# Deeper adjacency prefetch ring in the propagate sweep, with ring slots released by transposes

A Trainium2 kernel in raw Bass, reviewed for correctness before it was run.

## The reference

~~~python
import numpy as np
import jax
import jax.numpy as jnp
def _softmax(x, axis=-1):
    return jax.nn.softmax(x, axis=axis)
def _gelu(x):
    return jax.nn.gelu(x, approximate=True)
def _silu(x):
    return jax.nn.silu(x)
def _sigmoid(x):
    return jax.nn.sigmoid(x)
def _layernorm(x, axis=-1, eps=1e-05):
    m = jnp.mean(x, axis=axis, keepdims=True)
    v = jnp.var(x, axis=axis, keepdims=True)
    return (x - m) / jnp.sqrt(v + eps)
def _scatter_add(tgt, idx, src, axis=0):
    return tgt.at[idx].add(src)
def _segment_sum(src, seg, n):
    return jax.ops.segment_sum(src, seg, n)
kernel_name = 'mk_adj_ffn_d2_adj_r2_4d3652'
def setup_inputs(seed: int=0):
    np.random.seed(seed)
    _w = jnp.asarray
    def _rec_inputs():
        import jax
        import jax.numpy as jnp
        _gk = jax.random.key(seed)
        x = -9.29e-06 + 0.01 * jax.random.normal(jax.random.fold_in(_gk, 1), (8192, 128), jnp.float32)
        _w = (1.0 + jnp.arange(8192, dtype=jnp.float32)) ** (-0.5)
        _w = _w / _w.mean()
        _pij = jnp.clip(0.000488281 * _w[:, None] * _w[None, :], 0.0, 1.0)
        _a = jax.random.uniform(jax.random.fold_in(_gk, 2), (8192, 8192)) < _pij
        _af = _a.astype(jnp.float32)
        adj = _af
        return (x, adj)
    x, adj = _rec_inputs()
    def _L0_gnn_setup():
        import jax, jax.numpy as jnp
        import numpy as np
        N = 2048
        IN_C = 128
        OUT_C = 128
        H = 4
        D = OUT_C // H
        C_CURV = 1.0
        EPS = 1e-15
        MAX_TANH_ARG = 1.0 - 1e-05
        NEG_INF = -1e+30
        def logmap0(x, c):
            sqrt_c = jnp.sqrt(c)
            xn = jnp.maximum(jnp.linalg.norm(x, axis=-1, keepdims=True), EPS)
            arg = jnp.minimum(sqrt_c * xn, MAX_TANH_ARG)
            return jnp.arctanh(arg) * x / (sqrt_c * xn)
        def expmap0(v, c):
            sqrt_c = jnp.sqrt(c)
            vn = jnp.maximum(jnp.linalg.norm(v, axis=-1, keepdims=True), EPS)
            return jnp.tanh(sqrt_c * vn) * v / (sqrt_c * vn)
        key = jax.random.key(seed)
        k_x, k_adj, k_w, k_al, k_ar = jax.random.split(key, 5)
        x = 0.01 * jax.random.normal(k_x, (N, IN_C), dtype=jnp.float32)
        adj = (jax.random.uniform(k_adj, (N, N)) < 0.004).astype(jnp.float32)
        lim_w = float(np.sqrt(6.0 / (IN_C + OUT_C)))
        W = jax.random.uniform(k_w, (OUT_C, IN_C), minval=-lim_w, maxval=lim_w, dtype=jnp.float32)
        lim_a = float(np.sqrt(6.0 / (H + D)))
        a_l = jax.random.uniform(k_al, (H, D), minval=-lim_a, maxval=lim_a, dtype=jnp.float32)
        a_r = jax.random.uniform(k_ar, (H, D), minval=-lim_a, maxval=lim_a, dtype=jnp.float32)
        bias = jnp.zeros((OUT_C,), dtype=jnp.float32)
        return {'x': x, 'adj': adj, 'W': W, 'a_l': a_l, 'a_r': a_r, 'bias': bias}
    _L0_gnn_all = _L0_gnn_setup()
    _L0_gnn_in = {k: v for k, v in _L0_gnn_all.items() if k in ('W', 'a_l', 'a_r', 'bias')}
    del _L0_gnn_all
    def _L0_ffn_setup():
        import jax, jax.numpy as jnp
        import numpy as np
        D_MODEL = 128
        D_STATE = 64
        D_CONV = 4
        EXPAND = 2
        HEADDIM = 64
        D_INNER = EXPAND * D_MODEL
        NHEADS = D_INNER // HEADDIM
        CONV_DIM = D_INNER + 2 * D_STATE
        D_IN_PROJ = 2 * D_INNER + 2 * D_STATE + NHEADS
        CHUNK = 128
        EPS = 1e-05
        def segsum(a):
            T = a.shape[-1]
            cs = jnp.cumsum(a, axis=-1)
            ss = cs[..., :, None] - cs[..., None, :]
            mask = jnp.tril(jnp.ones((T, T), dtype=bool))
            return jnp.where(mask, ss, -jnp.inf)
        def mamba2_block(x, W_in, conv_w, conv_b, dt_bias, A_log, D, norm_w, W_out, W_lin, b_lin):
            Bsz, L, _ = x.shape
            zxbcdt = x @ W_in
            z, xBC, dt = jnp.split(zxbcdt, [D_INNER, D_INNER + CONV_DIM], axis=-1)
            xp = jnp.pad(xBC, ((0, 0), (D_CONV - 1, 0), (0, 0)))
            conv = conv_b + sum((xp[:, k:k + L, :] * conv_w[:, k] for k in range(D_CONV)))
            xBC = jax.nn.silu(conv)
            xh, Bmat, Cmat = jnp.split(xBC, [D_INNER, D_INNER + D_STATE], axis=-1)
            dt = jax.nn.softplus(dt + dt_bias)
            A = -jnp.exp(A_log)
            nc = L // CHUNK
            xh = xh.reshape(Bsz, nc, CHUNK, NHEADS, HEADDIM)
            Bc = Bmat.reshape(Bsz, nc, CHUNK, D_STATE)
            Cc = Cmat.reshape(Bsz, nc, CHUNK, D_STATE)
            dtc = dt.reshape(Bsz, nc, CHUNK, NHEADS)
            dA = jnp.einsum('bclh,h->bhcl', dtc, A)
            A_cum = jnp.cumsum(dA, axis=-1)
            Lmat = jnp.exp(segsum(dA))
            xdt = xh * dtc[..., None]
            Y_diag = jnp.einsum('bcln,bcsn,bhcls,bcshp->bclhp', Cc, Bc, Lmat, xdt)
            decay_states = jnp.exp(A_cum[..., -1:] - A_cum)
            states = jnp.einsum('bcln,bhcl,bclhp->bchpn', Bc, decay_states, xdt)
            chunk_decay = jnp.exp(A_cum[..., -1])
            def step(h, inp):
                s, d = inp
                return (h * d[..., None, None] + s, h)
            _, prevs = jax.lax.scan(step, jnp.zeros_like(states[:, 0]), (jnp.moveaxis(states, 1, 0), jnp.moveaxis(chunk_decay, 2, 0)))
            prevs = jnp.moveaxis(prevs, 0, 1)
            Y_off = jnp.einsum('bcln,bchpn,bhcl->bclhp', Cc, prevs, jnp.exp(A_cum))
            Y = (Y_diag + Y_off + xh * D[:, None]).reshape(Bsz, L, D_INNER)
            Y = Y * jax.nn.silu(z)
            Y = Y * jax.lax.rsqrt(jnp.mean(Y * Y, axis=-1, keepdims=True) + EPS) * norm_w
            out = Y @ W_out
            return out @ W_lin + b_lin
        key = jax.random.key(seed)
        ks = jax.random.split(key, 12)
        B, L = (8, 2048)
        def gauss(k, shape, scale):
            return jax.random.normal(k, shape, dtype=jnp.float32) * scale
        return {'x': gauss(ks[0], (B, L, D_MODEL), 1.0), 'W_in': gauss(ks[1], (D_MODEL, D_IN_PROJ), D_MODEL ** (-0.5)), 'conv_w': gauss(ks[2], (CONV_DIM, D_CONV), 0.3), 'conv_b': gauss(ks[3], (CONV_DIM,), 0.1), 'dt_bias': jax.random.uniform(ks[4], (NHEADS,), minval=-4.0, maxval=-1.0), 'A_log': jnp.log(jax.random.uniform(ks[5], (NHEADS,), minval=1.0, maxval=16.0)), 'D': jnp.ones((NHEADS,), jnp.float32), 'norm_w': jnp.ones((D_INNER,), jnp.float32), 'W_out': gauss(ks[6], (D_INNER, D_MODEL), D_INNER ** (-0.5)), 'W_lin': gauss(ks[7], (D_MODEL, D_MODEL), D_MODEL ** (-0.5)), 'b_lin': jnp.zeros((D_MODEL,), jnp.float32)}
    _L0_ffn_all = _L0_ffn_setup()
    _L0_ffn_in = {k: v for k, v in _L0_ffn_all.items() if k in ('W_in', 'conv_w', 'conv_b', 'dt_bias', 'A_log', 'D', 'norm_w', 'W_out', 'W_lin', 'b_lin')}
    del _L0_ffn_all
    def _L1_gnn_setup():
        import jax, jax.numpy as jnp
        import numpy as np
        N = 5000
        F = 128
        key = jax.random.key(seed)
        k1, k2 = jax.random.split(key)
        x = jax.random.normal(k1, (N, F), dtype=jnp.float32)
        A = jax.random.uniform(k2, (N, N), dtype=jnp.float32)
        W = jnp.ones((F,), dtype=jnp.float32)
        return {'input': x, 'A': A, 'W': W}
    _L1_gnn_all = _L1_gnn_setup()
    _L1_gnn_in = {k: v for k, v in _L1_gnn_all.items() if k in ('W',)}
    del _L1_gnn_all
    def _L1_ffn_setup():
        import jax, jax.numpy as jnp
        import numpy as np
        N_EXPERTS = 8
        TOP_K = 2
        key = jax.random.key(seed)
        ks = jax.random.split(key, 5)
        B, T, C, E, H = (8, 1024, 128, 8, 341)
        scale = 1.0 / np.sqrt(C)
        return {'x': jax.random.normal(ks[0], (B, T, C), dtype=jnp.float32), 'router_w': jax.random.normal(ks[1], (E, C), dtype=jnp.float32) * scale, 'w1': jax.random.normal(ks[2], (E, H, C), dtype=jnp.float32) * scale, 'w2': jax.random.normal(ks[3], (E, C, H), dtype=jnp.float32) * (1.0 / np.sqrt(H)), 'w3': jax.random.normal(ks[4], (E, H, C), dtype=jnp.float32) * scale}
    _L1_ffn_all = _L1_ffn_setup()
    _L1_ffn_in = {k: v for k, v in _L1_ffn_all.items() if k in ('router_w', 'w1', 'w2', 'w3')}
    del _L1_ffn_all
    return {'x': x, 'adj': adj, 'L0_gnn_W': _L0_gnn_in['W'], 'L0_gnn_a_l': _L0_gnn_in['a_l'], 'L0_gnn_a_r': _L0_gnn_in['a_r'], 'L0_gnn_bias': _L0_gnn_in['bias'], 'L0_ffn_W_in': _L0_ffn_in['W_in'], 'L0_ffn_conv_w': _L0_ffn_in['conv_w'], 'L0_ffn_conv_b': _L0_ffn_in['conv_b'], 'L0_ffn_dt_bias': _L0_ffn_in['dt_bias'], 'L0_ffn_A_log': _L0_ffn_in['A_log'], 'L0_ffn_D': _L0_ffn_in['D'], 'L0_ffn_norm_w': _L0_ffn_in['norm_w'], 'L0_ffn_W_out': _L0_ffn_in['W_out'], 'L0_ffn_W_lin': _L0_ffn_in['W_lin'], 'L0_ffn_b_lin': _L0_ffn_in['b_lin'], 'L1_gnn_W': _L1_gnn_in['W'], 'L1_ffn_router_w': _L1_ffn_in['router_w'], 'L1_ffn_w1': _L1_ffn_in['w1'], 'L1_ffn_w2': _L1_ffn_in['w2'], 'L1_ffn_w3': _L1_ffn_in['w3']}
def reference(x, adj, L0_gnn_W, L0_gnn_a_l, L0_gnn_a_r, L0_gnn_bias, L0_ffn_W_in, L0_ffn_conv_w, L0_ffn_conv_b, L0_ffn_dt_bias, L0_ffn_A_log, L0_ffn_D, L0_ffn_norm_w, L0_ffn_W_out, L0_ffn_W_lin, L0_ffn_b_lin, L1_gnn_W, L1_ffn_router_w, L1_ffn_w1, L1_ffn_w2, L1_ffn_w3):
    import jax
    import jax.numpy as jnp
    def _L0_gnn_ref(x, adj, W, a_l, a_r, bias):
        import jax, jax.numpy as jnp
        import numpy as np
        N = 2048
        IN_C = 128
        OUT_C = 128
        H = 4
        D = OUT_C // H
        C_CURV = 1.0
        EPS = 1e-15
        MAX_TANH_ARG = 1.0 - 1e-05
        NEG_INF = -1e+30
        def logmap0(x, c):
            sqrt_c = jnp.sqrt(c)
            xn = jnp.maximum(jnp.linalg.norm(x, axis=-1, keepdims=True), EPS)
            arg = jnp.minimum(sqrt_c * xn, MAX_TANH_ARG)
            return jnp.arctanh(arg) * x / (sqrt_c * xn)
        def expmap0(v, c):
            sqrt_c = jnp.sqrt(c)
            vn = jnp.maximum(jnp.linalg.norm(v, axis=-1, keepdims=True), EPS)
            return jnp.tanh(sqrt_c * vn) * v / (sqrt_c * vn)
        n = x.shape[0]
        x_tan = logmap0(x, C_CURV)
        h = (x_tan @ W.T).reshape(n, H, D)
        e_l = jnp.einsum('nhd,hd->nh', h, a_l)
        e_r = jnp.einsum('nhd,hd->nh', h, a_r)
        logits = e_l[:, None, :] + e_r[None, :, :]
        logits = jax.nn.leaky_relu(logits, negative_slope=0.2)
        adj_hat = adj + jnp.eye(n, dtype=adj.dtype)
        mask = (adj_hat > 0)[:, :, None]
        logits = jnp.where(mask, logits, NEG_INF)
        attn = jax.nn.softmax(logits, axis=1)
        out = jnp.einsum('ijh,jhd->ihd', attn, h).reshape(n, -1)
        out = out + bias
        out = jax.nn.silu(out)
        return expmap0(out, C_CURV)
    def _L0_ffn_ref(x, W_in, conv_w, conv_b, dt_bias, A_log, D, norm_w, W_out, W_lin, b_lin):
        import jax, jax.numpy as jnp
        import numpy as np
        D_MODEL = 128
        D_STATE = 64
        D_CONV = 4
        EXPAND = 2
        HEADDIM = 64
        D_INNER = EXPAND * D_MODEL
        NHEADS = D_INNER // HEADDIM
        CONV_DIM = D_INNER + 2 * D_STATE
        D_IN_PROJ = 2 * D_INNER + 2 * D_STATE + NHEADS
        CHUNK = 128
        EPS = 1e-05
        def segsum(a):
            T = a.shape[-1]
            cs = jnp.cumsum(a, axis=-1)
            ss = cs[..., :, None] - cs[..., None, :]
            mask = jnp.tril(jnp.ones((T, T), dtype=bool))
            return jnp.where(mask, ss, -jnp.inf)
        def mamba2_block(x, W_in, conv_w, conv_b, dt_bias, A_log, D, norm_w, W_out, W_lin, b_lin):
            Bsz, L, _ = x.shape
            zxbcdt = x @ W_in
            z, xBC, dt = jnp.split(zxbcdt, [D_INNER, D_INNER + CONV_DIM], axis=-1)
            xp = jnp.pad(xBC, ((0, 0), (D_CONV - 1, 0), (0, 0)))
            conv = conv_b + sum((xp[:, k:k + L, :] * conv_w[:, k] for k in range(D_CONV)))
            xBC = jax.nn.silu(conv)
            xh, Bmat, Cmat = jnp.split(xBC, [D_INNER, D_INNER + D_STATE], axis=-1)
            dt = jax.nn.softplus(dt + dt_bias)
            A = -jnp.exp(A_log)
            nc = L // CHUNK
            xh = xh.reshape(Bsz, nc, CHUNK, NHEADS, HEADDIM)
            Bc = Bmat.reshape(Bsz, nc, CHUNK, D_STATE)
            Cc = Cmat.reshape(Bsz, nc, CHUNK, D_STATE)
            dtc = dt.reshape(Bsz, nc, CHUNK, NHEADS)
            dA = jnp.einsum('bclh,h->bhcl', dtc, A)
            A_cum = jnp.cumsum(dA, axis=-1)
            Lmat = jnp.exp(segsum(dA))
            xdt = xh * dtc[..., None]
            Y_diag = jnp.einsum('bcln,bcsn,bhcls,bcshp->bclhp', Cc, Bc, Lmat, xdt)
            decay_states = jnp.exp(A_cum[..., -1:] - A_cum)
            states = jnp.einsum('bcln,bhcl,bclhp->bchpn', Bc, decay_states, xdt)
            chunk_decay = jnp.exp(A_cum[..., -1])
            def step(h, inp):
                s, d = inp
                return (h * d[..., None, None] + s, h)
            _, prevs = jax.lax.scan(step, jnp.zeros_like(states[:, 0]), (jnp.moveaxis(states, 1, 0), jnp.moveaxis(chunk_decay, 2, 0)))
            prevs = jnp.moveaxis(prevs, 0, 1)
            Y_off = jnp.einsum('bcln,bchpn,bhcl->bclhp', Cc, prevs, jnp.exp(A_cum))
            Y = (Y_diag + Y_off + xh * D[:, None]).reshape(Bsz, L, D_INNER)
            Y = Y * jax.nn.silu(z)
            Y = Y * jax.lax.rsqrt(jnp.mean(Y * Y, axis=-1, keepdims=True) + EPS) * norm_w
            out = Y @ W_out
            return out @ W_lin + b_lin
        return mamba2_block(x, W_in, conv_w, conv_b, dt_bias, A_log, D, norm_w, W_out, W_lin, b_lin)
    def _L1_gnn_ref(input, A, W):
        import jax, jax.numpy as jnp
        import numpy as np
        N = 5000
        F = 128
        hidden = input * W
        return A @ hidden
    def _L1_ffn_ref(x, router_w, w1, w2, w3):
        import jax, jax.numpy as jnp
        import numpy as np
        N_EXPERTS = 8
        TOP_K = 2
        B, T, C = x.shape
        flat = x.reshape(-1, C)
        logits = flat @ router_w.T
        probs = jax.nn.softmax(logits, axis=-1)
        topk_probs, topk_idx = jax.lax.top_k(probs, TOP_K)
        topk_probs = topk_probs / (jnp.sum(topk_probs, axis=-1, keepdims=True) + 1e-09)
        onehot = jax.nn.one_hot(topk_idx, N_EXPERTS, dtype=flat.dtype)
        gates = jnp.einsum('nk,nke->ne', topk_probs, onehot)
        h1 = jnp.einsum('nc,ehc->neh', flat, w1)
        h3 = jnp.einsum('nc,ehc->neh', flat, w3)
        h = jax.nn.silu(h1) * h3
        y = jnp.einsum('neh,ech->nec', h, w2)
        out = jnp.einsum('ne,nec->nc', gates, y)
        return out.reshape(B, T, C)
    x = x + _L0_gnn_ref(_layernorm(x, axis=-1), adj, L0_gnn_W, L0_gnn_a_l, L0_gnn_a_r, L0_gnn_bias)
    x = x + _L0_ffn_ref(_layernorm(x, axis=-1)[None], L0_ffn_W_in, L0_ffn_conv_w, L0_ffn_conv_b, L0_ffn_dt_bias, L0_ffn_A_log, L0_ffn_D, L0_ffn_norm_w, L0_ffn_W_out, L0_ffn_W_lin, L0_ffn_b_lin)[0]
    x = x + _L1_gnn_ref(_layernorm(x, axis=-1), adj, L1_gnn_W)
    x = x + _L1_ffn_ref(_layernorm(x, axis=-1)[None], L1_ffn_router_w, L1_ffn_w1, L1_ffn_w2, L1_ffn_w3)[0]
    return x
_drawn_inputs = setup_inputs
def setup_inputs(seed=0):
    import zlib
    import numpy as np
    out = dict(_drawn_inputs(seed))
    spreads = {'L0_gnn_bias': (0.0, 0.1),
     'L0_ffn_D': (1.0, 0.2),
     'L0_ffn_norm_w': (1.0, 0.2),
     'L0_ffn_b_lin': (0.0, 0.1),
     'L1_gnn_W': (1.0, 0.2)}
    factors = {'L0_ffn_A_log': 4.401}
    for name, (base, spread) in spreads.items():
        noise = np.random.default_rng([zlib.crc32(name.encode()), seed]).standard_normal(out[name].shape)
        drawn = base * np.exp(spread * noise) if base else spread * noise
        out[name] = jnp.asarray(drawn.astype(out[name].dtype))
    for name, factor in factors.items():
        out[name] = (out[name] * factor).astype(out[name].dtype)
    return out
~~~

## The kernel before

This version passed the check below.

Parts that the change does not touch are left out, as marked.

~~~python
import concourse.bass as bass
from concourse import mybir
from contextlib import ExitStack
FP32 = mybir.dt.float32
BF16 = mybir.dt.bfloat16
UINT32 = mybir.dt.uint32
ALU = mybir.AluOpType
ACT = mybir.ActivationFunctionType
AX = mybir.AxisListType
P = 128
C = 128
TB = 4
BLK = P * TB
H = 4
D = C // H
DV = D + 1
LN_EPS = 1e-5
class Scope:
    def __init__(self, nc, ctx, name):
        self.nc, self.ctx, self.name = nc, ctx, name
    def sb(self, name, shape, dt=FP32):
        return self.ctx.enter_context(self.nc.sbuf_tensor(f"{self.name}_{name}", shape, dt))
    def ps(self, name, shape, dt=FP32):
        return self.ctx.enter_context(self.nc.psum_tensor(f"{self.name}_ps_{name}", shape, dt))
    def sem(self, name):
        return self.ctx.enter_context(self.nc.semaphore(f"{self.name}_{name}"))
# ... lines 27 to 44 left out
def attention_layer(nc, x, adj, W, W_T, a_l, a_r, left_t, values_d, sums_d):
    N = x.shape[0]
    NT, NB = N // P, N // BLK
    assert NB & (NB - 1) == 0
    CH = BLK
    JC = CH // P
    x_tiles = x.rearrange("(t p) c -> p t c", p=P)
    keep = ExitStack()
    with keep:
# ... lines 54 to 58 left out
        with ExitStack() as ctx:
# ... lines 60 to 120 left out
            with nc.Block() as block:
# ... lines 122 to 158 left out
                def _(act):
# ... lines 160 to 169 left out
                    with act.Fori(0, NB // 2) as pair:
                        for u in range(2):
                            act.wait_ge(t_ps, pair * 2 + (u + 1))
                            nc.scalar.activation(xt[:, u, :], ps_t[:, u, :], ACT.Copy).then_inc(xt_ready, 1)
                            act.wait_ge(proj_ps, pair * 2 + (u + 1))
# ... lines 175 to 261 left out
                def _(pe):
# ... lines 263 to 267 left out
                    with pe.Fori(0, NB // 2) as pair:
                        for u in range(2):
                            b = pair * 2 + u
                            pe.wait_ge(xn_ready, b + 1)
                            for i in range(TB):
                                op = nc.tensor.transpose(ps_t[:, u, i * P:(i + 1) * P], xn[:, u, i, :], ident[:, 0, :])
                            op.then_inc(t_ps, 1)
                            pe.wait_ge(xt_ready, b + 1)
                            pe.wait_ge(hid_ready, b)
# ... lines 277 to 289 left out
def attention_sweep(nc, N, adj, left_t, values_d, sums_d, right, scale01, ident, fold):
    NT = N // P
    WT = 8
    WB = WT * P
    NW = N // WB
    HALF = BLK
    ST = 2
    BT = 16
    NBODY = NT // BT
    LT = 2
    R = 4
    ONE = 0x38
    DVH = 3 * DV
    VW = 2 * DVH
# ... lines 304 to 306 left out
    with ExitStack() as ctx:
# ... lines 308 to 346 left out
        STEPS = BT // ST
        PER_PASS = NBODY * STEPS
        GROUPS = NT // 4
        LOG_NW = NW.bit_length() - 1
        DVE_STEP, DVE_TILE = 3, 1
        CHAINED = 6
# ... lines 353 to 368 left out
        with nc.Block() as block:
            @block.sync
            def _(sp):
                def load_adj(ib, group, u):
                    sp.wait_ge(adj_ready, ib * (GROUPS * 2) + group * 2 + (A0 - 1 + u))
                    sp.dma_start(adjr[:, u, :, :],
                                 adj_rows[:, bass.ds(ib * WT, WT), bass.ds((group * 2 + u) * (LT * P), LT * P)]
                                 ).then_inc(adj_in[u], 16)
                def load_left(ib, h):
                    row = left_t[h:h + 1, bass.ds(ib * WB, WB)].squeeze(0)
# ... lines 379 to 396 left out
            def _(pool):
                pool.sem_inc(num_free, 1)
                pool.sem_inc(adj_ready, A0)
                def mask_rows(ib, group):
                    away = ((group >> 1) + ib * (NW - 1)) & (NW - 1)
                    away = pool.snap((away + (NW - 1)) >> LOG_NW)
                    odd = pool.snap((group & 1) * 4)
                    if not isinstance(away, int):
                        away = away.with_bounds(min_val=0, max_val=1)
                    add = ident[:, bass.ds(away, 1), :].squeeze(1)
                    for u in range(2):
                        pool.wait_ge(adj_in[u], ib * (GROUPS * 16) + group * 16 + 16)
                        pool.sem_inc(carried_pool, 1)
                        for m in range(LT):
                            diag = adjr[:, u, bass.ds(odd + (2 * u + m), 1), m * P:(m + 1) * P].squeeze(1)
                            nc.gpsimd.tensor_tensor(diag, diag, add, ALU.add).then_inc(diag_done, 1)
                        pool.wait_ge(diag_done, ib * (GROUPS * 4) + group * 4 + (u + 1) * LT)
                        pool.wait_ge(t_ps, ib * (GROUPS * 4) + group * 4 + (T0 - 2 + 2 * u))
                        pool.sem_inc(carried_pool, 1)
                        nc.gpsimd.tensor_scalar(rows_mask[:, u, :, :], adjr[:, u, :, :], 0.0, None,
                                                ALU.is_gt).then_inc(adj_ready, 1)
                def head_pass(ib, h, jb, produce):
                    if produce:
                        mask_rows(ib + 1, jb + h * NBODY)
                def end(ib):
                    pool.wait_ge(num_ready, ib * H + (H + 1))
                    pool.dma_start(sums_d[bass.ds(ib * WT, WT), :, :].rearrange("t p x -> p t x"),
                                   num[:, :, :, :].rearrange("p t h v -> p t (h v)")).then_inc(num_out, 16)
                    pool.wait_ge(num_out, ib * 16 + 16)
                    pool.sem_inc(num_free, 1)
                with pool.Fori(0, GROUPS) as group:
                    mask_rows(0, group)
                blocks(pool, head_pass, end)
                pool.wait_ge(num_out, 16 * NW)
            @block.scalar
            def _(act):
                act.sem_inc(sel1_ready, L0)
                act.sem_inc(fold_ps, 1)
                def copy_sums(ib, h):
                    act.wait_ge(sel_free, ib * (H * PER_PASS) + ((h + 1) * PER_PASS + F0))
# ... lines 437 to 454 left out
            def _(dve):
                dve.sem_inc(num_ready, 1)
                dve.sem_inc(mask_ready, M0)
                nc.vector.tensor_scalar(neg_right[:, :, :], right[:, DVE_STEP * ST + DVE_TILE::BT, :], -1.0, None,
                                        ALU.mult).then_inc(side_dve, 1)
# ... lines 460 to 464 left out
                def make_mask(ib, group, i):
                    tile = ib * (GROUPS * 4) + group * 4 + i
                    dve.wait_ge(t_ps, tile + (T0 + 1))
                    row = (ib & 1) * NT + group * 4 + i
                    nc.vector.tensor_scalar(mask[:, bass.ds(row, 1), :].squeeze(1), ps_t[:, i % 2, :], float(ONE), None,
                                            ALU.mult).then_inc(mask_ready, 1)
                def copy_sums(ib, h):
# ... lines 472 to 475 left out
                def sum_branches(ib, h):
# ... lines 477 to 480 left out
                    for b in range(2):
                        folded = ps_f[:, b, 0:4 * 2 * DV].rearrange("p (i g v) -> p g i v", i=4, g=2)
                        tiles = bass.ds(ib * WT + b * 4, 4)
                        out = num[:, b * 4:b * 4 + 4, h, :]
                        row = [scale01[:, tiles, g, h:h + 1].to_broadcast([P, 4, DV]) for g in range(2)]
# ... lines 486 to 488 left out
                    assert link.ops == CHAINED
                    dve.sem_inc(num_ready, 1)
                def head_pass(ib, h, jb, produce):
                    number = body_number(ib, h, jb)
                    for k in range(STEPS):
# ... lines 494 to 500 left out
                        dve.wait_ge(sel_free, step + (F0 - R + 1))
                        rows = mask32[:, bass.ds((ib & 1) * NT + jb * BT + k * ST, ST), :]
                        nc.vector.tensor_tensor(sel32[:, k % R, 1, :, :], side32[:, k % R, :, :], rows,
                                                ALU.bitwise_and).then_inc(sel1_ready, 1)
# ... lines 505 to 516 left out
                def end(ib):
                    copy_sums(ib, H - 1)
                    sum_branches(ib, H - 1)
                with dve.Fori(0, GROUPS) as group:
                    for i in range(4):
                        make_mask(0, group, i)
# ... lines 523 to 525 left out
            def _(pe):
                pe.sem_inc(sel_free, F0)
                pe.sem_inc(t_ps, T0)
                pe.sem_inc(acc_act, 1)
                pe.sem_inc(acc_dve, 1)
                def transposes(ib, group, i):
                    if i % LT == 0:
                        pe.wait_ge(adj_ready, ib * (GROUPS * 2) + group * 2 + (i // LT + A0 + 1))
                    pe.wait_ge(mask_ready, ib * (GROUPS * 4) + group * 4 + (i + M0 - 1))
                    for t in range(WT):
                        op = nc.tensor.transpose(ps_t[:, i % 2, t * P:(t + 1) * P],
                                                 rows_mask[:, i // LT, t, (i % LT) * P:(i % LT + 1) * P],
                                                 ident16[:, :])
                    op.then_inc(t_ps, 1)
                def fold_sums(ib, h):
                    pe.wait_ge(num_ready, ib * H + (h + 1))
# ... lines 542 to 550 left out
                def head_pass(ib, h, jb, produce):
# ... lines 552 to 555 left out
                    for k in range(STEPS):
# ... lines 557 to 561 left out
                        for g, ready in ((1, step + (L0 + 1)), (0, step + 1)):
                            pe.wait_ge((sel0_ready, sel1_ready)[g], ready)
                            pe.sem_inc(carried_pe, 1)
                            for j in range(ST):
                                for a in range(2):
# ... lines 567 to 574 left out
                pe.wait_ge(ident_ready, 1)
                with pe.Fori(0, GROUPS) as group:
                    for i in range(4):
                        transposes(0, group, i)
                blocks(pe, head_pass, lambda ib: fold_sums(ib, H - 1))
HM = 4
PM = 64
DI = HM * PM
S = 64
TAPS = 4
SSM_EPS = 1e-5
def mamba_layer(nc, x, sums_d, bias, w_zdt, w_xbc, conv_w, conv_b, dt_bias, a_log, d_skip, norm_w, w_out_t, w_lin, b_lin, x2):
    N = x.shape[0]
    NT, NB = N // P, N // BLK
# ... lines 589 to 591 left out
    with keep:
# ... lines 593 to 607 left out
        with ExitStack() as ctx:
            s = Scope(nc, ctx, "ssmprep")
            Q = 4
            TQ = NT // Q
# ... lines 612 to 653 left out
            xn_ready = s.sem("xn_ready")
            t_ps = s.sem("t_ps")
            ut_ready = s.sem("ut_ready")
            dt_ps = s.sem("dt_ps")
# ... lines 658 to 663 left out
            with nc.Block() as block:
# ... lines 665 to 698 left out
                def _(act):
# ... lines 700 to 713 left out
                    nc.scalar.activation(root[:, :], tmp[:, :], ACT.Sqrt).then_inc(rooted, 1)
                    with act.Fori(0, NB // 2) as pair:
                        for u in range(2):
                            b = pair * 2 + u
                            act.wait_ge(t_ps, b + 1)
                            nc.scalar.activation(ut[:, bass.ds(b * BLK, BLK)], ps_t[:, u, :],
                                                 ACT.Copy).then_inc(ut_ready, 1)
                    act.wait_ge(w_in, 16 * 11)
# ... lines 722 to 731 left out
                def _(dve):
                    link = Chain(dve, chain_dve)
                    dve.wait_ge(x_in, 32)
                    for qt in range(Q):
# ... lines 736 to 739 left out
                        link(nc.vector.tensor_tensor(out.rearrange("p t (h d) -> p t h d", h=H), num[:, :, :, 0:D],
                                                     rec[:, tiles, :].unsqueeze(3).to_broadcast([P, TQ, H, D]), ALU.mult))
                        dve.sem_inc(sums_used, 1)
                        nc.vector.tensor_tensor(out, out, arow[:, :].unsqueeze(1).to_broadcast([P, TQ, C]),
                                                ALU.add).then_inc(out_ready, 1)
# ... lines 745 to 758 left out
                        link(op)
                    with dve.Fori(0, NT) as t:
                        nc.vector.bn_stats(stats[:, t, :], xr[:, t, :]).then_inc(stats_done, 1)
                    dve.wait_ge(stats_done, NT)
# ... lines 763 to 766 left out
                    dve.wait_ge(w_in, 16 * 11)
                    with dve.Fori(0, NB // 2) as pair:
                        for u in range(2):
                            b = pair * 2 + u
                            dve.wait_ge(t_ps, b)
                            for i in range(TB):
                                op = nc.vector.tensor_scalar(xn[:, u, i, :], xr[:, b * TB + i, :],
                                                             mean[:, bass.ds(b * TB + i, 1)],
                                                             rstd[:, bass.ds(b * TB + i, 1)],
                                                             ALU.subtract, ALU.mult)
                            op.then_inc(xn_ready, 1)
                            dve.wait_ge(xn_ready, b + 1)
                            rows = xr[:, bass.ds(b * TB, TB), :]
                            nc.vector.tensor_tensor(rows, rows, brow[:, :].unsqueeze(1).to_broadcast([P, TB, C]), ALU.add)
                    for g in range(2):
# ... lines 782 to 809 left out
                def _(pe):
                    pe.wait_ge(consts, 5)
                    pe.wait_ge(w_in, 16 * 11)
                    for g in range(2):
                        nc.tensor.matmul(ps_w[:, g * C:(g + 1) * C], wot[:, g * P:(g + 1) * P], wl[:, :],
                                         start=True, stop=True).then_inc(wc_ps, 1)
                    with pe.Fori(0, NB // 2) as pair:
                        for u in range(2):
                            b = pair * 2 + u
                            pe.wait_ge(xn_ready, b + 1)
                            pe.wait_ge(ut_ready, b)
                            for i in range(TB):
                                op = nc.tensor.transpose(ps_t[:, u, i * P:(i + 1) * P], xn[:, u, i, :], ident[:, :])
                            op.then_inc(t_ps, 1)
                    pe.wait_ge(ut_ready, NB)
                    for t in range(NT):
# ... lines 826 to 832 left out
        with ExitStack() as ctx:
# ... lines 834 to 870 left out
            with nc.Block() as block:
# ... lines 872 to 875 left out
                def _(pool):
                    nc.gpsimd.memset(raw[:, :, :], 0.0).then_inc(sem["cleared"], 1)
                    nc.gpsimd.memset(hs[:, :, :], 0.0).then_inc(sem["cleared"], 1)
                    with pool.Fori(0, NB // 2) as pair:
                        for u in range(2):
                            b = pair * 2 + u
                            pool.wait_ge(sem["z_ps"], b * TB)
                            nc.gpsimd.tensor_copy(ub[:, u, :], ut[:, bass.ds(b * BLK, BLK)]).then_inc(sem["ub_ready"], 1)
                            for c in range(TB):
                                q, p = b * TB + c, c % 2
# ... lines 886 to 910 left out
                def _(act):
                    act.wait_ge(sem["cleared"], 2)
                    with act.Fori(0, NB // 2) as pair:
                        for u in range(2):
                            b = pair * 2 + u
# ... lines 916 to 923 left out
                            for c in range(TB):
# ... lines 925 to 936 left out
                                nc.scalar.activation(junk[:, :], y[:, p, :], ACT.Square,
                                                     accum_out=ss[:, bass.ds(q, 1)]).then_inc(sem["square_done"], 1)
                                act.wait_ge(sem["yt_ps"], q + 1)
                                nc.scalar.activation(yt[:, p, :], ps_z[:, DI:2 * DI], ACT.Copy).then_inc(sem["yt_ready"], 1)
# ... lines 941 to 945 left out
                def _(dve):
                    per_block = 3 * (TAPS - 1) + 1 + 3 * TB
                    dve.wait_ge(sem["cleared"], 2)
                    def heads(v):
                        return v.rearrange("p (h d) -> p h d", h=HM)
                    with dve.Fori(0, NB // 2) as pair:
                        for u in range(2):
                            b = pair * 2 + u
# ... lines 954 to 966 left out
                            link(nc.vector.tensor_copy(raw[:, :, 0:TAPS - 1], raw[:, :, BLK:BLK + TAPS - 1]))
                            dve.sem_inc(sem["halo_done"], 1)
                            dve.wait_ge(sem["yd_ps"], b * TB)
                            for g in range(3):
# ... lines 971 to 1017 left out
                    dve.wait_ge(sem["yo_ready"], NT)
                    with dve.Fori(0, NT) as t:
                        nc.vector.scalar_tensor_tensor(out=xr[:, t, :], in0=yo[:, t, :], scalar=ss[:, bass.ds(t, 1)],
                                                       in1=xr[:, t, :], op0=ALU.mult,
                                                       op1=ALU.add).then_inc(sem["x_out"], 1)
                @block.tensor
                def _(pe):
                    with pe.Fori(0, NB // 2) as pair:
                        for u in range(2):
                            b = pair * 2 + u
# ... lines 1028 to 1081 left out
E = 8
TOP = 2
HID = 341
GATE_EPS = 1e-9
HID_TILES = [(h0, min(P, HID - h0)) for h0 in range(0, HID, P)]
def propagate_layer(nc, x2, adj, w_row, router_t, w1_t, w3_t, w2_t, out):
    N = x2.shape[0]
    NT, NB = N // P, N // BLK
    x2_tiles = x2.rearrange("(t p) c -> p t c", p=P)
    out_tiles = out.rearrange("(t p) c -> p t c", p=P)
    adj_rows = adj.rearrange("(t p) c -> p t c", p=P)
    keep = ExitStack()
    with keep:
# ... lines 1095 to 1103 left out
        with ExitStack() as ctx:
# ... lines 1105 to 1120 left out
            with nc.Block() as block:
# ... lines 1122 to 1137 left out
                    link(nc.gpsimd.iota(count8[:, :], pattern=[[1, E]], base=0, channel_multiplier=0))
                    link(nc.gpsimd.tensor_copy(eye8[:, :], count8[:, :]))
                @block.scalar
                def _(act):
                    act.wait_ge(var_ready, 1)
                    nc.scalar.activation(root[:, :], tmp[:, :], ACT.Sqrt).then_inc(rooted, 1)
                @block.vector
                def _(dve):
                    link = Chain(dve, chain_dve)
                    dve.wait_ge(x_in, 16)
                    with dve.Fori(0, NT) as t:
                        nc.vector.bn_stats(stats[:, t, :], xr[:, t, :]).then_inc(stats_done, 1)
                    dve.wait_ge(stats_done, NT)
                    row_statistics(nc, link, stats, mean[:, :], var[:, :], tmp[:, :])
                    nc.vector.tensor_scalar(tmp[:, :], var[:, :], LN_EPS, None, ALU.add).then_inc(var_ready, 1)
                    dve.wait_ge(rooted, 1)
                    link(nc.vector.reciprocal(rstd[:, :], root[:, :]))
                    dve.wait_ge(w_in, 16 * (4 + len(HID_TILES)))
                    with dve.Fori(0, NB) as b:
                        step = Chain(dve, chain_dve, b * 2 + link.count)
                        for i in range(TB):
                            op = nc.vector.tensor_scalar(hid[:, b * TB + i, :], xr[:, b * TB + i, :],
                                                         mean[:, bass.ds(b * TB + i, 1)],
                                                         rstd[:, bass.ds(b * TB + i, 1)], ALU.subtract, ALU.mult)
                        step(op)
                        rows = hid[:, bass.ds(b * TB, TB), :]
                        step(nc.vector.tensor_tensor(rows, rows, wrow[:, :].unsqueeze(1).to_broadcast([P, TB, C]),
                                                     ALU.mult))
        with ExitStack() as ctx:
            s = Scope(nc, ctx, "sweep")
            adjr = s.sb("adjr", [P, 2, TB, BLK])
            adjt = s.sb("adjt", [P, 2, BLK])
            acct = s.sb("acct", [C, BLK])
            xo = s.sb("xo", [P, 2, TB, C])
            xn = s.sb("xn", [P, TB, C])
            xt = s.sb("xt", [C, BLK])
            stats = s.sb("stats", [P, TB, 6])
            mv = s.sb("mv", [P, TB, 2])
            ve = s.sb("ve", [P, TB])
            rstd = s.sb("rstd", [P, TB])
            lg = s.sb("lg", [P, TB, E])
            pr = s.sb("pr", [P, TB, E])
            hot = s.sb("hot", [P, TB, E])
            gate = s.sb("gate", [P, TB, E])
            m4 = s.sb("m4", [P, TB])
            top = s.sb("top", [P, TB, 8])
            topi = s.sb("topi", [P, TB, 8], UINT32)
            topf = s.sb("topf", [P, TB, 8])
            wk = s.sb("wk", [P, TB, TOP])
            th = s.sb("th", [P, 2, BLK])
            pa = s.sb("pa", [P, 2, BLK])
            hh = s.sb("hh", [P, 2, BLK])
            ps_acc = s.ps("acc", [P, BLK])
            ps_h = s.ps("h", [P, 4, BLK])
            ps_m = s.ps("m", [P, BLK])
            ps_y = s.ps("y", [P, 2, BLK])
            adj_in = [s.sem(f"adj_in{u}") for u in range(2)]
            names = ("t_ps mm_done acct_ready back_ps x3_ready ve_ready rooted xn_ready xt_ps xt_ready "
                     "router_ps lg_ready exp_done gate_ready pa_ready h_ps th_ready hh_ready y_ps y_used carried chain_dve").split()
            sem = {n: s.sem(n) for n in names}
            x_out = [s.sem(f"x_out{u}") for u in range(2)]
            adjt_ready = [s.sem(f"adjt_ready{u}") for u in range(2)]
            NU = E * len(HID_TILES)
            NCH = NT // TB
            with nc.Block() as block:
                @block.sync
                def _(sp):
                    with sp.Fori(0, NB // 2) as pair:
                        for v in range(2):
                            ib = pair * 2 + v
                            with sp.Fori(0, NCH // 2) as cp:
                                for u in range(2):
                                    sp.wait_ge(sem["mm_done"], ib * NT + (cp * 2 + u) * TB)
                                    sp.dma_start(adjr[:, u, :, :],
                                                 adj_rows[:, bass.ds(ib * TB, TB), bass.ds((cp * 2 + u) * BLK, BLK)]
                                                 ).then_inc(adj_in[u], 16)
                @block.gpsimd
                def _(pool):
                    pool.sem_inc(sem["mm_done"], TB)
                    with pool.Fori(0, NB // 2) as pair:
                        for v in range(2):
                            ib = pair * 2 + v
                            pool.wait_ge(sem["y_used"], (ib + 1) * E)
                            pool.dma_start(out_tiles[:, bass.ds(ib * TB, TB), :], xo[:, v, :, :]).then_inc(x_out[v], 16)
                    for v in range(2):
                        pool.wait_ge(x_out[v], 16 * (NB // 2))
                @block.scalar
                def _(act):
                    with act.Fori(0, NB // 2) as pair:
                        for v in range(2):
                            ib = pair * 2 + v
                            for j in range(1, NT, 2):
                                act.wait_ge(sem["t_ps"], ib * NT + (j + 1))
                                nc.scalar.activation(adjt[:, 1, :], ps_h[:, 1, :], ACT.Copy).then_inc(adjt_ready[1], 1)
                            act.wait_ge(sem["mm_done"], (ib + 1) * NT + TB)
                            nc.scalar.activation(acct[:, :], ps_acc[:, :], ACT.Copy).then_inc(sem["acct_ready"], 1)
                            act.wait_ge(sem["ve_ready"], ib + 1)
                            nc.scalar.activation(ve[:, :], ve[:, :], ACT.Sqrt).then_inc(sem["rooted"], 1)
                            act.wait_ge(sem["xt_ps"], ib + 1)
                            nc.scalar.activation(xt[:, :], ps_m[:, :], ACT.Copy).then_inc(sem["xt_ready"], 1)
                            act.wait_ge(sem["lg_ready"], ib + 1)
                            nc.scalar.activation(pr[:, :, :], lg[:, :, :], ACT.Exp).then_inc(sem["exp_done"], 1)
                            for n in range(NU):
                                h0, hn = HID_TILES[n % len(HID_TILES)]
                                act.wait_ge(sem["h_ps"], ib * NU + (n + 1))
                                nc.scalar.activation(th[0:hn, n % 2, :], ps_h[0:hn, 2 * (n % 2), :], ACT.Tanh,
                                                     scale=0.5).then_inc(sem["th_ready"], 1)
                @block.vector
                def _(dve):
                    per_block = 27
                    def carry():
                        dve.sem_inc(sem["carried"], 1)
                    with dve.Fori(0, NB // 2) as pair:
                        for v in range(2):
                            ib = pair * 2 + v
                            link = Chain(dve, sem["chain_dve"], ib * per_block)
                            for j in range(0, NT, 2):
                                dve.wait_ge(sem["t_ps"], ib * NT + (j + 1))
                                nc.vector.tensor_copy(adjt[:, 0, :], ps_h[:, 0, :]).then_inc(adjt_ready[0], 1)
                            x3 = xo[:, v, :, :]
                            dve.wait_ge(x_out[v], pair * 16)
                            dve.wait_ge(sem["back_ps"], ib + 1)
                            nc.vector.tensor_tensor(x3, xr[:, bass.ds(ib * TB, TB), :],
                                                    ps_m[:, :].rearrange("p (t c) -> p t c", t=TB),
                                                    ALU.add).then_inc(sem["x3_ready"], 1)
                            dve.wait_ge(sem["x3_ready"], ib + 1)
                            for i in range(TB):
                                op = nc.vector.bn_stats(stats[:, i, :], x3[:, i, :])
                            link(op)
                            carry()
                            for i in range(TB):
                                op = nc.vector.bn_aggr(mv[:, i, :], stats[:, i, :])
                            link(op)
                            nc.vector.tensor_scalar(ve[:, :], mv[:, :, 1], LN_EPS, None, ALU.add).then_inc(sem["ve_ready"], 1)
                            dve.wait_ge(sem["rooted"], ib + 1)
                            link(nc.vector.reciprocal(rstd[:, :], ve[:, :]))
                            for i in range(TB):
                                op = nc.vector.tensor_scalar(xn[:, i, :], x3[:, i, :], mv[:, i, 0:1], rstd[:, i:i + 1],
                                                             ALU.subtract, ALU.mult)
                            op.then_inc(sem["xn_ready"], 1)
                            dve.wait_ge(sem["router_ps"], ib + 1)
                            link(nc.vector.tensor_scalar(lg[:, :, :], ps_m[:, 0:TB * E].rearrange("p (t e) -> p t e", e=E),
                                                         1.0, None, ALU.mult))
                            link(nc.vector.tensor_reduce(m4[:, :], lg[:, :, :], AX.X, ALU.max))
                            nc.vector.tensor_tensor(lg[:, :, :], lg[:, :, :], m4[:, :].unsqueeze(2).to_broadcast([P, TB, E]),
                                                    ALU.subtract).then_inc(sem["lg_ready"], 1)
                            dve.wait_ge(sem["exp_done"], ib + 1)
                            link(nc.vector.tensor_reduce(m4[:, :], pr[:, :, :], AX.X, ALU.add))
# ... lines 1286 to 1302 left out
                                link(nc.vector.tensor_tensor(to[:, :, :], places,
                                                             topf[:, :, r:r + 1].to_broadcast([P, TB, E]), ALU.is_equal))
                                link(nc.vector.tensor_tensor(to[:, :, :], to[:, :, :],
                                                             wk[:, :, r:r + 1].to_broadcast([P, TB, E]), ALU.mult))
                            link(nc.vector.tensor_tensor(gate[:, :, :], gate[:, :, :], hot[:, :, :], ALU.add))
                            def add_expert(e):
                                dve.wait_ge(sem["y_ps"], ib * E + (e + 1))
                                if e > 0:
                                    dve.wait_ge(sem["y_used"], ib * E + e)
                                for i in range(TB):
                                    op = nc.vector.scalar_tensor_tensor(
                                        out=x3[:, i, :], in0=ps_y[:, e % 2, i * C:(i + 1) * C],
                                        scalar=gate[:, i, e:e + 1], in1=x3[:, i, :], op0=ALU.mult, op1=ALU.add)
                                op.then_inc(sem["y_used"], 1)
                            for n in range(NU):
                                h0, hn = HID_TILES[n % len(HID_TILES)]
                                dve.wait_ge(sem["th_ready"], ib * NU + (n + 1))
                                dve.wait_ge(sem["hh_ready"], ib * NU + n)
                                nc.vector.scalar_tensor_tensor(out=pa[0:hn, n % 2, :], in0=th[0:hn, n % 2, :], scalar=1.0,
                                                               in1=ps_h[0:hn, 2 * (n % 2), :], op0=ALU.add,
                                                               op1=ALU.mult).then_inc(sem["pa_ready"], 1)
                                dve.wait_ge(sem["pa_ready"], ib * NU + (n + 1))
                                nc.vector.tensor_tensor(hh[0:hn, n % 2, :], pa[0:hn, n % 2, :],
                                                        ps_h[0:hn, 2 * (n % 2) + 1, :], ALU.mult).then_inc(sem["hh_ready"], 1)
                                if n >= 4 and (n - 4) % 3 == 0:
                                    add_expert((n - 4) // 3)
                            add_expert(E - 1)
                            assert link.ops == per_block, link.ops
                @block.tensor
                def _(pe):
                    with pe.Fori(0, NB // 2) as pair:
                        for v in range(2):
                            ib = pair * 2 + v
                            def transposes(j):
                                u = (j // TB) % 2
                                if j % TB == 0:
                                    pe.wait_ge(adj_in[u], ib * (NCH // 2 * 16) + 16 * (j // (2 * TB) + 1))
                                if j >= 2:
                                    pe.wait_ge(adjt_ready[j % 2], ib * (NT // 2) + j // 2)
                                for i in range(TB):
                                    op = nc.tensor.transpose(ps_h[:, j % 2, i * P:(i + 1) * P],
                                                             adjr[:, u, i, (j % TB) * P:(j % TB + 1) * P], ident[:, :])
                                op.then_inc(sem["t_ps"], 1)
                            pe.wait_ge(sem["hh_ready"], ib * NU)
                            transposes(0)
                            for j in range(NT):
                                if j + 1 < NT:
                                    transposes(j + 1)
                                pe.wait_ge(adjt_ready[j % 2], ib * (NT // 2) + (j // 2 + 1))
                                nc.tensor.matmul(ps_acc[:, :], hid[:, j, :], adjt[:, j % 2, :], start=(j == 0),
                                                 stop=(j == NT - 1)).then_inc(sem["mm_done"], 1)
                            pe.wait_ge(sem["acct_ready"], ib + 1)
                            for i in range(TB):
                                op = nc.tensor.transpose(ps_m[:, i * C:(i + 1) * C], acct[:, i * P:(i + 1) * P], ident[:, :])
                            op.then_inc(sem["back_ps"], 1)
                            pe.wait_ge(sem["xn_ready"], ib + 1)
                            for i in range(TB):
                                op = nc.tensor.transpose(ps_m[:, i * P:(i + 1) * P], xn[:, i, :], ident[:, :])
                            op.then_inc(sem["xt_ps"], 1)
                            pe.wait_ge(sem["xt_ready"], ib + 1)
                            for i in range(TB):
                                op = nc.tensor.matmul(ps_m[:, i * E:(i + 1) * E], xt[:, i * P:(i + 1) * P], rt[:, :],
                                                      start=True, stop=True)
                            op.then_inc(sem["router_ps"], 1)
                            def hidden(n):
                                e, (h0, hn) = n // len(HID_TILES), HID_TILES[n % len(HID_TILES)]
                                if n >= 2:
# ... lines 1370 to 1390 left out
def build(nc, ins, out):
    N = ins["x"].shape[0]
    left_t = nc.dram_tensor("left_t", (H, N), FP32).ap()
    values_d = nc.dram_tensor("values_d", (H, P, N // P, 2 * 3 * DV), BF16).ap()
    sums_d = nc.dram_tensor("sums_d", (N // P, P, H * DV), FP32).ap()
    x2 = nc.dram_tensor("x2", (N, C), FP32).ap()
# ... lines 1397 to 1400 left out
def kernel(**inputs):
# ... lines 1402 to 1423 left out
    for name, value in laid.items():
        a = _np.ascontiguousarray(value)
        arrays[f"in_{name}_dram"] = a
        ins[name] = nc.dram_tensor(f"in_{name}_dram", a.shape, _mybir.dt.from_np(a.dtype), kind="ExternalInput").ap()
    out = nc.dram_tensor("out_0_dram", laid["x"].shape, FP32, kind="ExternalOutput").ap()
# ... lines 1429 to 1432 left out
~~~

## The change

The propagate layer streams each block row of `adj` through an SBUF ring, transposes it on the TensorEngine and accumulates it against `hid`. The change deepens the ring `adjr` from two chunks to `AR = 4`, with one DMA semaphore per slot. A slot is now released when its transposes finish (`t_ps`) instead of when the dependent matmuls finish (`mm_done`). The initial credit moves from `mm_done` to `t_ps` as `T0 = AR * TB`, and the waits on both semaphores are rebased, so that more loads stay in flight and the next block's first chunks arrive during the expert phase.

~~~diff
--- before.py
+++ after.py
@@ -1164,9 +1164,11 @@
                         step(nc.vector.tensor_tensor(rows, rows, wrow[:, :].unsqueeze(1).to_broadcast([P, TB, C]),
                                                      ALU.mult))
         with ExitStack() as ctx:
             s = Scope(nc, ctx, "sweep")
-            adjr = s.sb("adjr", [P, 2, TB, BLK])
+            AR = 4
+            T0 = AR * TB
+            adjr = s.sb("adjr", [P, AR, TB, BLK])
             adjt = s.sb("adjt", [P, 2, BLK])
             acct = s.sb("acct", [C, BLK])
             xo = s.sb("xo", [P, 2, TB, C])
             xn = s.sb("xn", [P, TB, C])
@@ -1190,9 +1192,9 @@
             ps_acc = s.ps("acc", [P, BLK])
             ps_h = s.ps("h", [P, 4, BLK])
             ps_m = s.ps("m", [P, BLK])
             ps_y = s.ps("y", [P, 2, BLK])
-            adj_in = [s.sem(f"adj_in{u}") for u in range(2)]
+            adj_in = [s.sem(f"adj_in{u}") for u in range(AR)]
             names = ("t_ps mm_done acct_ready back_ps x3_ready ve_ready rooted xn_ready xt_ps xt_ready "
                      "router_ps lg_ready exp_done gate_ready pa_ready h_ps th_ready hh_ready y_ps y_used carried chain_dve").split()
             sem = {n: s.sem(n) for n in names}
             x_out = [s.sem(f"x_out{u}") for u in range(2)]
@@ -1204,17 +1206,16 @@
                 def _(sp):
                     with sp.Fori(0, NB // 2) as pair:
                         for v in range(2):
                             ib = pair * 2 + v
-                            with sp.Fori(0, NCH // 2) as cp:
-                                for u in range(2):
-                                    sp.wait_ge(sem["mm_done"], ib * NT + (cp * 2 + u) * TB)
+                            with sp.Fori(0, NCH // AR) as cp:
+                                for u in range(AR):
+                                    sp.wait_ge(sem["t_ps"], ib * NT + (cp * AR + u + 1) * TB)
                                     sp.dma_start(adjr[:, u, :, :],
-                                                 adj_rows[:, bass.ds(ib * TB, TB), bass.ds((cp * 2 + u) * BLK, BLK)]
+                                                 adj_rows[:, bass.ds(ib * TB, TB), bass.ds((cp * AR + u) * BLK, BLK)]
                                                  ).then_inc(adj_in[u], 16)
                 @block.gpsimd
                 def _(pool):
-                    pool.sem_inc(sem["mm_done"], TB)
                     with pool.Fori(0, NB // 2) as pair:
                         for v in range(2):
                             ib = pair * 2 + v
                             pool.wait_ge(sem["y_used"], (ib + 1) * E)
@@ -1226,11 +1227,11 @@
                     with act.Fori(0, NB // 2) as pair:
                         for v in range(2):
                             ib = pair * 2 + v
                             for j in range(1, NT, 2):
-                                act.wait_ge(sem["t_ps"], ib * NT + (j + 1))
+                                act.wait_ge(sem["t_ps"], ib * NT + (j + 1 + T0))
                                 nc.scalar.activation(adjt[:, 1, :], ps_h[:, 1, :], ACT.Copy).then_inc(adjt_ready[1], 1)
-                            act.wait_ge(sem["mm_done"], (ib + 1) * NT + TB)
+                            act.wait_ge(sem["mm_done"], (ib + 1) * NT)
                             nc.scalar.activation(acct[:, :], ps_acc[:, :], ACT.Copy).then_inc(sem["acct_ready"], 1)
                             act.wait_ge(sem["ve_ready"], ib + 1)
                             nc.scalar.activation(ve[:, :], ve[:, :], ACT.Sqrt).then_inc(sem["rooted"], 1)
                             act.wait_ge(sem["xt_ps"], ib + 1)
@@ -1251,9 +1252,9 @@
                         for v in range(2):
                             ib = pair * 2 + v
                             link = Chain(dve, sem["chain_dve"], ib * per_block)
                             for j in range(0, NT, 2):
-                                dve.wait_ge(sem["t_ps"], ib * NT + (j + 1))
+                                dve.wait_ge(sem["t_ps"], ib * NT + (j + 1 + T0))
                                 nc.vector.tensor_copy(adjt[:, 0, :], ps_h[:, 0, :]).then_inc(adjt_ready[0], 1)
                             x3 = xo[:, v, :, :]
                             dve.wait_ge(x_out[v], pair * 16)
                             dve.wait_ge(sem["back_ps"], ib + 1)
@@ -1329,15 +1330,16 @@
                             add_expert(E - 1)
                             assert link.ops == per_block, link.ops
                 @block.tensor
                 def _(pe):
+                    pe.sem_inc(sem["t_ps"], T0)
                     with pe.Fori(0, NB // 2) as pair:
                         for v in range(2):
                             ib = pair * 2 + v
                             def transposes(j):
-                                u = (j // TB) % 2
+                                u = (j // TB) % AR
                                 if j % TB == 0:
-                                    pe.wait_ge(adj_in[u], ib * (NCH // 2 * 16) + 16 * (j // (2 * TB) + 1))
+                                    pe.wait_ge(adj_in[u], ib * (NCH // AR * 16) + 16 * (j // (AR * TB) + 1))
                                 if j >= 2:
                                     pe.wait_ge(adjt_ready[j % 2], ib * (NT // 2) + j // 2)
                                 for i in range(TB):
                                     op = nc.tensor.transpose(ps_h[:, j % 2, i * P:(i + 1) * P],
~~~

## The check

The check is the build for the chip, then a run in the instruction-level simulator with its race detector on. The run must end, and the outputs must be finite and agree with the reference within bounds. The ways it can end:

A. it passes
B. a data race: two accesses to the same memory (SBUF, PSUM or DRAM) that nothing orders, a PSUM bank conflict among them
C. a semaphore race: a wait that different increments can meet, or an increment or clear that is not ordered with a wait and can change what the wait sees
D. deadlock or hang: instructions wait on each other for ever, whether the build finds the cycle, the simulator stops, or the run times out
E. NaN or inf turns up in an output or on the way
F. wrong values: finite, but they differ from the reference by more than the check allows
G. a read of memory that was never written or still holds another tile's data, or an access out of bounds
H. the build refuses the kernel: no space, an operand or instruction that the hardware rules do not allow, or a check of the builder such as low-precision accumulation
I. the chip stops the program with an error

## The review, before the run

Sizes: N = 8192, NT = 64, NB = 16, TB = 4, NCH = 16, AR = 4, T0 = 16. `NCH // AR` is exactly 4, so the SP loop covers all 16 chunks of a block.

**Reuse of an `adjr` slot (highest risk).** Number the chunks globally, g = 16·ib + 4·cp + u.
- SP waits for `ib * NT + (cp * AR + u + 1) * TB`, which is 4(g+1). PE starts `t_ps` at 16, so the wait needs 4(g−3) transpose groups finished, which is chunks 0 to g−4.
- Chunk g overwrites chunk g−4, so the release is exact, with no slack and no excess.
- Chunks 0 to 3 need 4, 8, 12 and 16, all met by the seed. Chunk 4 needs 20, the end of chunk 0.
- The increment sits on the last of four transposes, and PE completes in program order, so all four reads of `adjr` are over. The matmuls read `adjt`, not `adjr`, so `mm_done` is not needed for the release.
- Across a block edge the formula continues: ib = 1, chunk 0 needs 68, which is 52 groups, the end of chunk 12. Chunk 12 is the last user of slot 0.

**Load completion.** Slot u receives 4 loads per block. PE waits for `ib * (NCH // AR * 16) + 16 * (j // (AR * TB) + 1)`, with `u = (j // TB) % AR`. For j = 20: u = 1, second load, 32 in block 0. Correct. Two DMAs never share a semaphore in flight, because a slot's next load follows PE's wait on the previous one.

**`t_ps` consumers.** ACT and DVE now wait for `ib * NT + (j + 1 + T0)`, so the seed cannot release a copy early. Only PE increments the semaphore: its `sem_inc` precedes the loop, then come 64 increments per block. No second engine competes, unlike the old `mm_done`, which took increments from both Pool and PE.

**`mm_done`.** The Pool seed is gone, and ACT's wait drops `+ TB` to `(ib + 1) * NT`. That is exactly the matmul count after block ib. SP no longer waits on it. The hidden lines lie in the gate arithmetic and in the PE expert code and are stated to be untouched; a stale offset there looks unlikely.

**`adjt` and `ps_h`.** Transpose j is issued after matmul j−2, so the rebased `t_ps` wait still protects `adjt[:, j % 2]` from overwrite. `ps_h` slots are guarded by the unchanged `adjt_ready` waits, and at block starts by `hh_ready >= ib * NU`. SP's earlier prefetch touches no PSUM.

**Deadlock.** The seed is PE's first instruction and waits for nothing. SP can then load four chunks. PE needs only chunk c to advance, and advancing releases chunk c+4. Prefetch into the next block needs no event from that block. No cycle.

**Space.** `adjr` grows from 16 to 32 KiB per partition. `xr` and `hid` take 64 KiB and the expert weights roughly 34 KiB. The other sweep tiles add about 27 KiB, for about 160 KiB. The Trainium skill's "SBUF — State Buffer" page gives roughly 208 KiB usable. Two more semaphores bring this scope to 30, and the largest value is 1040.

**Indices and dtypes.** The last slice starts at 15·512 and ends at 8192. Every slot is written before it is read. Arithmetic and accumulation order are unchanged, so numerics are as before.

**Least trusted place:** the SP wait on `t_ps`. It is an exact-fit credit, and it rests on the last transpose's increment covering the three before it. The "PSUM — Partial Sum Buffer" page says matmuls start and complete in program order, and the `adjt` copies already relied on the same increment.

Chances: A 90%, B 3%, C 2%, D 2%, E 0.5%, F 1%, G 0.5%, H 1%, I 0%.

Forecast: A

## The result

The version passed the check.

## Which parts matter

Each of these was run through the same check:

- the change without its part at lines 1208 to 1216 (from `with sp.Fori(0, NCH // 2) as cp:`) of the kernel before: deadlocked ("DeadlockException: Deadlock detected! / simulate(): machine quiescent with 7 timeline(s) still parked — deadlock: /   core 0 I-11365: parked on SemWait { wait: SyncWait { sync_type: semaphore, id: 226, ant_name: Some("sweep_t_ps"), wait_mode: sem_ge_reg, wait_value: None, wait_reg: Some("Activation_tmp_11362") }, receive_overhead_ns: 8 }")
- the change without its part at lines 1230 to 1232 (from `act.wait_ge(sem["t_ps"], ib * NT + (j + 1))`) of the kernel before: read memory that it had not written, or went out of bounds ("RuntimeError: Attempt to read data for psum tensor sweep_ps_h (id: 20) accessed memory that's potentially conflicting with /   - prep_ps_h (line 24, ")
- the change without its part at lines 1255 to 1255 (from `dve.wait_ge(sem["t_ps"], ib * NT + (j + 1))`) of the kernel before: read memory that it had not written, or went out of bounds ("RuntimeError: Attempt to read data for psum tensor sweep_ps_h (id: 20) accessed memory that's potentially conflicting with /   - ssmprep_ps_t (line 24, ")

## Why

The change holds because one number, the `t_ps` seed, is used consistently by its producer, by the slot release and by both copy engines.

**Slot reuse.** PE opens with `pe.sem_inc(sem["t_ps"], T0)`, where T0 = 4·4 = 16. SP waits for `ib * NT + (cp * AR + u + 1) * TB` before loading. With chunk g = 16·ib + 4·cp + u, that is 4(g+1), or 4(g−3) real transpose groups. All groups of chunks 0 to g−4 are then done, and chunk g−4 is the last occupant of the slot. Chunks 0 to 3 need 4, 8, 12 and 16, which the seed alone covers. At ib = 1, chunk 0 needs 68, the end of chunk 12, so the formula continues over the block edge.

The matmuls read `adjt`, not `adjr`, so the transposes are the last readers of a slot. A seed larger by TB would let a load overwrite the chunk still being transposed, a data race (not run).

**Load completion.** Four semaphores now serve four slots, and PE indexes them with `u = (j // TB) % AR`. SP's loop must match. The run without the part at lines 1208 to 1216 kept the old SP loop, and with it Pool's old seed of `mm_done`. That loop increments only `adj_in[0]` and `adj_in[1]`, and the run deadlocked.

In code order, PE calls `transposes(8)` in its j = 7 iteration, before the matmul of that iteration, and waits there on `adj_in[2]`, which nothing increments. `t_ps` stays at 16 + 8 = 24. ACT's next copy, j = 9, wants 26. This agrees with the printed park of the Activation engine on `sweep_t_ps`.

**The copies' waits.** Seeding `t_ps` would release a copy that still counted from zero 16 groups early. ACT's first copy, j = 1, would wait for 2, and DVE's, j = 0, for 1; a seed of 16 meets both. The runs with the old waits at lines 1230 to 1232 and at line 1255 each failed on a read of `sweep_ps_h` that conflicted with an earlier tensor; the printed part of the message names `prep_ps_h` in the first and `ssmprep_ps_t` in the second. The added `+ T0` makes each copy wait for its own transposes.

**`mm_done`.** Pool's seed of TB is gone, and ACT's wait dropped the same TB to `(ib + 1) * NT`, exactly the matmuls issued by then. A leftover `+ TB` would make ACT wait for 68 in block 0. PE issues 64 matmuls and then waits on `acct_ready`, which ACT raises only after that wait, so both would stop. This slip alone is not run: the run at lines 1230 to 1232 restored it too, but failed first on the PSUM read.

**`adjt` and `ps_h`.** Transpose group j is issued after matmul j−2, so a copy released by group j cannot overwrite `adjt[:, j % 2]` under its reader. The `adjt_ready` waits and the block-start `hh_ready` wait still guard `ps_h`.

**Not settled.** No run moves the SP credit by one step, removes PE's seed, or keeps the old slot index. No run shows whether the deeper ring is faster.

## On a chip

No chip run is shown. The slot release takes the increment on the last of four transposes to cover the reads of the other three; the Trainium skill's "TensorE: Matmul & The Clock Gate" page supports this, since it says matmuls start and complete in program order and that a transpose is a matmul in transpose mode. Whether the extra loads in flight save time on a chip rests on nothing shown.

## The review in hindsight

The forecast was right. The deciding step was to number the chunks globally and reduce SP's wait to 4(g+1), so that against the seed of 16 chunk g is released exactly when chunk g−4 is fully transposed.

The second useful step was to check every other reader of the newly seeded semaphore: "so the seed cannot release a copy early." The two runs that put the old copy waits back failed in just that way. The check of PE's slot index against SP's loop is borne out by the deadlock of the run with the old loop.

The place named as least trusted, the exact-fit credit in SP's wait, is closed by arithmetic and by the pass. No run perturbs it by one step, so the evidence does not show how little room it has.

## What to carry to other kernels

When initial credit moves onto a semaphore that already has consumers, rebase every wait on it. Here a copy wait left at the old base was met by the seed, and the copy read PSUM before the transposes had written it. When a ring's depth changes, change the producer's loop, the per-slot semaphores and the consumer's slot index together; here the producer left at the old, smaller depth left PE waiting on `adj_in[2]`, which nothing increments. Work the release formula out with numbers for the seeded first loads and across the edge of the outer loop.
